# A change to a kernel

A Trainium2 kernel in raw Bass. Each change is traced through the code before it is run; then its result is given, and at the end why.

## The inputs

The reference program's inputs, by name, type and shape:

~~~text
x: float32 [4, 128, 64, 64]
L0_conv_g_w: float32 [64, 128]
L0_conv_g_b: float32 [64]
L0_conv_theta_w: float32 [64, 128]
L0_conv_theta_b: float32 [64]
L0_conv_phi_w: float32 [64, 128]
L0_conv_phi_b: float32 [64]
L0_conv_W_w: float32 [128, 64]
L0_conv_W_b: float32 [128]
L1_conv_Wq: float32 [128, 128]
L1_conv_bq: float32 [128]
L1_conv_Wk: float32 [128, 128]
L1_conv_bk: float32 [128]
L1_conv_Wv: float32 [128, 128]
L1_conv_bv: float32 [128]
~~~

## The kernel

This version passes the check below. Parts that the changes do not touch are left out, as marked.

~~~python
from contextlib import ExitStack
import concourse.bass as bass
from concourse import mybir
ALU = mybir.AluOpType
ACT = mybir.ActivationFunctionType
AX = mybir.AxisListType
F32 = mybir.dt.float32
F32R = mybir.dt.float32r
P = 128
QB = 512
KT = 128
TPG = 2
GC = TPG * QB
SUB = QB // P
# ... lines 15 to 18 left out
HI_SLOTS = (2, 3, 0, 1)
LAG = 3
BATCH = 2
# ... lines 22 to 32 stand in the diff
TAKE_AT = 3
FOLD_AT = {None: (None, None), 0: (1, 1), 1: (3, 2)}
DEN_AT = 5
RDEN_AT, RDEN_AT_PAIRS = 8, 9
OUT_AT, OUT_AT_PAIRS = 10, 11
# ... lines 38 to 42 left out
NEXT_Q_AT, NEXT_Q_AT_PAIRS = 14, 15
DIAG_AT = 14
ROW_AT = 15
K_LO_AT = 12
V_LO_AT = 13
WHOLE_CHUNK = 1
WHOLE = (2, 3)
HALVED = tuple(s for s in range(16) if s not in WHOLE)
# ... lines 51 to 56 stand in the diff
        self.t, self.layer, self.b, self.keys = t, layer, b, keys
        self.prev, self.prev_nth, self.prev_b = prev, prev_nth, prev_b
        self.prepares, self.made, self.made_keys = prepares, made, made_keys
        self.prepared_before, self.nxt = prepared_before, nxt
        self.opening, self.late_values = opening, late_values
class Step:
    def __init__(self, stage, i, i_known, blocks):
        self.stage, self.layer, self.b, self.i, self.i_known = stage, stage.layer, stage.b, i, i_known
        self.parity = i_known % 2
        self.g = stage.t * blocks + i
        self.nth = self.b * blocks + i
        self.opens = i_known == 0
        self.prev = stage.prev if self.opens else self.layer
        self.prev_nth = stage.prev_nth if self.opens else self.nth - 1
        self.prev_b = stage.prev_b if self.opens else self.b
        self.prev_i = blocks - 1 if self.opens else i - 1
        last = i_known == blocks - 1
        self.nxt = self.layer if not last else stage.nxt[0] if stage.nxt else None
        self.nxt_b = self.b if not last else stage.nxt[1] if stage.nxt else None
# ... lines 76 to 83 stand in the diff
            self.next_q = (self.layer, self.b, i + 2)
        elif stage.nxt:
            self.next_q = (stage.nxt[0], stage.nxt[1], i_known + 2 - blocks)
# ... lines 87 to 89 left out
def build(nc, x, consts, out):
    B, C, N = x.shape
    IC = P // 2
    assert C == P and 2 * IC == P and N % (2 * QB) == 0
    BLOCKS = N // QB
    TILES = N // KT
    GROUPS = TILES // TPG
    PIECES = SUB * BLOCKS
    PAIRS = PIECES // 2
# ... lines 99 to 105 stand in the diff
    SCALES = (1.0, float(C) ** -0.5)
    X_PARTS = 4
    pieces = [(t, c) for c in range(BLOCKS) for t in range(SUB)]
    pairs = [(t, c) for c in range(BLOCKS // 2) for t in range(SUB)]
    with ExitStack() as ctx:
        def sb(name, shape, dt=F32):
            return ctx.enter_context(nc.sbuf_tensor(name, shape, dt))
        def sem(name):
            return ctx.enter_context(nc.semaphore(name))
        mid = nc.dram_tensor("mid", [B, C, N], F32, kind="Internal").ap()
        scores = ctx.enter_context(nc.psum_tensor("scores", [P, 2, GC], F32))
        rough = ctx.enter_context(nc.psum_tensor("rough", [P, GC], F32))
        acc_out = ctx.enter_context(nc.psum_tensor("acc_out", [P, 2, QB], F32))
        query_max = rough[:, 0:SUB]
        keys_a = [sb(f"keys_a{n}", [P, N], F32R) for n in range(2)]
# ... lines 121 to 132 left out
        qry_a = sb("qry_a", [P, 2, QB], F32R)
        qry_b = sb("qry_b", [P, 2, QB], F32R)
        whole = sb("whole", [P, QB])
        probs_at = nc.sbuf_base
        probs = sb("probs", [P, P_BUFS, GC])
        sb("p_hi_tail", [P, len(HI_SLOTS) - SHARED_BUFS, GC], F32R)
        p_hi = nc.alloc_sbuf_tensor_at("p_hi", [P, len(HI_SLOTS), GC], F32R,
# ... lines 140 to 146 stand in the diff
        total = sb("total", [P, QB])
        o_sb = sb("o_sb", [P, QB])
        rparts = sb("rparts", [P, 2, SUB], F32R)
        rdiag = sb("rdiag", [P, 2, QB], F32R)
        result = sb("result", [P, QB])
        const_sb = sb("const_sb", [P, sum(w for _, w in CONST_PARTS)])
        part, at = {}, 0
        for name, width in CONST_PARTS:
            part[name] = const_sb[:, at:at + width]
            at += width
# ... lines 157 to 163 left out
        TH_B, PHI_B, OUT_B, Q_B, K_B, V_B, K_S = (vec[:, i:i + 1] for i in range(7))
# ... lines 165 to 180 left out
        p_q, h_q, l_q = sem("p_q"), sem("h_q"), sem("l_q")
        p_phi, h_phi, l_phi = sem("p_phi"), sem("h_phi"), sem("l_phi")
        p_g, h_g = sem("p_g"), sem("h_g")
        h_k, l_k = sem("h_k"), sem("l_k")
# ... lines 185 to 190 stand in the diff
        s_qmax = sem("s_qmax")
        s_diag = sem("s_diag")
        s_row = sem("s_row")
# ... lines 194 to 203 left out
        s_fold = sem("s_fold")
        s_seed = sem("s_seed")
        s_sent = [sem(f"s_sent_{n}") for n in range(TPG)]
# ... lines 207 to 217 left out
        def cols(t, i, n=QB):
            return t[:, bass.ds(i * n, n)] if not isinstance(i, int) else t[:, i * n:(i + 1) * n]
# ... lines 220 to 223 left out
        def held(c):
            return cols((g_vals, hold)[c // 4], c % 4)
        def rd(ap):
            return ap.bitcast(F32)
# ... lines 228 to 232 left out
        def run_all(eng, block):
            last = BLOCKS - 1
            run_stage(eng, Stage(0, 0, 0, keys=0, prepares="phi", made=1, made_keys=1, nxt=(0, 1, 1), opening=True), block)
            run_stage(eng, Stage(1, 0, 1, keys=1, prev=0, prev_nth=last, prev_b=0, prepares="kv", made=0,
                                 made_keys=0, prepared_before="phi", nxt=(1, 0, 0)), block)
            for b in range(B - 2):
                run_stage(eng, Stage(2 * b + 2, 1, b, keys=0, prev=0, prev_nth=(b + 1) * BLOCKS + last, prev_b=b + 1,
                                     prepares="phi", made=b + 2, made_keys=1, prepared_before="kv",
                                     nxt=(0, b + 2, 1)), block)
                run_stage(eng, Stage(2 * b + 3, 0, b + 2, keys=1, prev=1, prev_nth=b * BLOCKS + last,
                                     prev_b=b, prepares="kv", made=b + 1, made_keys=0, prepared_before="phi",
                                     nxt=(1, b + 1, 0)), block)
            run_stage(eng, Stage(2 * B - 2, 1, B - 2, keys=0, prev=0, prev_nth=(B - 1) * BLOCKS + last, prev_b=B - 1,
                                 prepares="late", made=B - 1, made_keys=1, prepared_before="kv",
                                 nxt=(1, B - 1, 1)), block)
            run_stage(eng, Stage(2 * B - 1, 1, B - 1, keys=1, prev=1, prev_nth=(B - 2) * BLOCKS + last, prev_b=B - 2,
# ... lines 249 to 253 left out
        def used(g, s):
            return g * GROUPS + s + 1 + P_BUFS
        def added(nth, s):
            return nth * ADDS + max(ADDED_0.index(s), 1) + P_BUFS
        def joined(nth):
            return nth * ADDS + ADDS + P_BUFS
        def sent_0(nth, s):
            return 16 * (nth * len(SENT_0) + SENT_0.index(s) + 1)
        def summed_0(eng, nth, s):
            if s == SEED_0:
                eng.wait_ge(s_copied, 16 * nth + 16)
            elif s in SENT_0:
# ... lines 266 to 270 left out
        def sent(nth, s):
            return 16 * (nth * len(SENT) // TPG + (s - SENT[0]) // TPG + 1)
# ... lines 273 to 276 left out
        def whole_of(g, s):
            return g * GROUPS + s + 3
        def summed(eng, nth, s):
            if s < 2 * SEEDS:
                eng.wait_ge(s_seed, seeded(nth, s))
            else:
                eng.wait_ge(s_sent[s % TPG], sent(nth, s))
        def probs_free_0(eng, st, s):
# ... lines 285 to 287 left out
            elif st.prev == 0:
                eng.wait_ge(s_used, used(st.g - 1, s + P_BUFS))
                summed_0(eng, st.prev_nth, s + P_BUFS)
            elif st.prev == 1 and s < SHARP_BUFS:
                eng.wait_ge(s_p_lo, halved(st.prev_nth, GROUPS - SHARP_BUFS + s))
                summed(eng, st.prev_nth, GROUPS - SHARP_BUFS + s)
            elif st.prev == 1:
                eng.wait_ge(s_used, used(st.g - 1, s + P_BUFS))
        def probs_free_1(eng, st, s):
            if s >= SHARP_BUFS or st.prev == 1:
                nth, g, last = st.nth, st.g, s - SHARP_BUFS
                if last < 0:
                    nth, g, last = st.prev_nth, st.g - 1, last + GROUPS
# ... lines 301 to 303 left out
                    eng.wait_ge(s_p_lo, halved(nth, last))
                summed(eng, nth, last)
            else:
# ... lines 307 to 317 stand in the diff
            if layer == 0:
                eng.wait_ge(s_plus, added(nth, GROUPS - 1))
# ... lines 320 to 323 left out
            else:
                eng.wait_ge(s_sent[0], sent(nth, GROUPS - 2))
                eng.wait_ge(s_sent[1], sent(nth, GROUPS - 1))
# ... lines 327 to 330 left out
            eng.tensor_tensor(total[:], *halves, ALU.add).then_inc(s_fold, 1)
        def add(eng, st, s):
            if s in ADDED_0[1:]:
                eng.wait_ge(s_whole, whole_of(st.g, s))
# ... lines 335 to 340 stand in the diff
                eng.wait_ge(s_plus, added(st.nth, ADDED_0[ADDED_0.index(s) - 1]))
                eng.tensor_tensor(sums[:], sums[:], probs[:, slot(st, s)], ALU.add).then_inc(s_plus, 1)
# ... lines 343 to 349 stand in the diff
            return cols(rough, m % 2)
        rough_pair = rough[:].rearrange("p (h c) -> p h c", c=QB)
        pair_banks = (rough_pair, acc_out[:])
        def half(h):
            return slice(h * IC, (h + 1) * IC)
        def tiles_of_half(src, h):
            return src.rearrange("p (a h k) -> p a h k", h=TPG, k=KT)[:, :, h]
# ... lines 357 to 363 stand in the diff
            early = sum(w for _, w in CONST_PARTS[:FIRST_CONSTS])
            sp.dma_start(const_sb[:, 0:early], consts[:, 0:early]).then_inc(s_const, 16)
            for k in range(X_PARTS):
                sp.dma_start(probs[:, k], cols(x[0], k, GC)).then_inc(s_x0[k], 16)
                if k == 1:
                    sp.dma_start(const_sb[:, early:], consts[:, early:]).then_inc(s_late_const, 16)
            def load_q(g, layer, b, i):
# ... lines 371 to 374 left out
                sp.dma_start(x_q[:], cols(image((x, mid)[layer], b), i)).then_inc(s_xq, 16)
            def load_residual(g, layer, b, i):
                sp.wait_ge(s_done, g + 2)
                settle(sp)
                sp.dma_start(x_res[:], cols(image((x, mid)[layer], b), i)).then_inc(s_xres, 16)
            def store_mid(b, i):
                settle(sp)
                sp.dma_start(cols(image(mid, b), i), mid_new[:]).then_inc(s_mid, 16)
            def store_out(b, i):
                settle(sp)
                sp.dma_start(cols(image(out, b), i), result[:]).then_inc(s_stored, 16)
            def load_kv(st, layer, c):
# ... lines 387 to 389 left out
                sp.dma_start(x_kv[:], cols(image((x, mid)[layer], st.stage.made), c)).then_inc(s_xkv, 16)
# ... lines 391 to 396 left out
            def load_prep(st):
                kind, made = st.stage.prepares, st.stage.made
                if kind is None:
                    return
                if st.stage.opening:
                    if st.opens:
                        sp.wait_ge(l_phi, BLOCKS + 1)
                        load_kv(st, 0, 0)
                    elif st.i_known < BLOCKS - 1:
                        phi_read(BLOCKS + st.i + 1)
                        load_kv(st, 0, st.i + 1)
                else:
                    if not st.opens:
                        (phi_read if kind == "phi" else kv_read)(made * BLOCKS + st.i)
                    elif st.stage.prepared_before == "kv":
# ... lines 412 to 415 left out
            def copy_probs(st):
                sp.wait_ge(s_whole, whole_of(st.g, SEED_0))
                if st.prev == 0:
                    sp.wait_ge(s_plus, joined(st.prev_nth))
                elif st.prev == 1:
                    sp.wait_ge(s_fold, st.g)
                settle(sp)
                sp.dma_start(sent_sums[:, 0], probs[:, slot(st, SEED_0)]).then_inc(s_copied, 16)
            def block_program(st):
                load_prep(st)
                if st.next_q:
                    load_q(st.g + 2, *st.next_q)
                if st.layer == 0:
                    copy_probs(st)
                if st.prev is not None:
                    sp.wait_ge(s_done, st.g + 2)
                    if st.prev == 1:
# ... lines 433 to 436 left out
                if st.stage.opening and st.opens:
# ... lines 438 to 446 left out
        def _(pe):
            mm = nc.tensor.matmul
            def project(place, w, src, done):
                mm(place, w, src, start=True, stop=True).then_inc(done, 1)
            def project_halves(place, src):
                for h in range(TPG):
                    last = mm(place[half(h), 0:HALF].rearrange("p (a k) -> p a k", k=KT), wt_phi[:, half(h)],
                              tiles_of_half(src, h), start=True, stop=True)
                last.then_inc(p_phi, 1)
            def project_keys(place, w, src, done):
                width = w.shape[1]
                for k in range(TPC):
                    last = mm(place[:, k * width:(k + 1) * width], src[:, k * KT:(k + 1) * KT], w,
                              start=True, stop=True)
                last.then_inc(done, 1)
            def next_queries(g, layer, place):
                pe.wait_ge(s_xq, 16 * g)
                project(place, (wt_theta, wt_q)[layer], x_q[:], p_q)
# ... lines 465 to 470 stand in the diff
                    last = mm(places[:, h], qry_a[half(h), parity, t * P:(t + 1) * P], cols(keys, c)[half(h)],
                              start=True, stop=True)
                last.then_inc(s_rough, 1)
            def shift_row(g, parity):
                pe.wait_ge(s_diag, g + 1)
                pe.wait_ge(s_done, g + 1)
                mm(acc_out[:, parity], ones_r[:], diag[:, parity], start=True, stop=True).then_inc(s_row, 1)
            def score_group(st, s, between=None):
                if st.layer == 1 and s >= 2:
                    pe.wait_ge(s_shifted, shifted(st.nth, s - 2))
                elif s < 2 and st.prev == 1:
# ... lines 482 to 488 stand in the diff
                hi, lo = keys_a[st.stage.keys], keys_b[st.stage.keys]
                g, parity = st.g, st.parity
                qa, qb = qry_a[:, parity], qry_b[:, parity]
                if st.layer == 0:
                    k = slice(s * KT, (s + 1) * KT)
                    products = [(hi[:, k], qa), (lo[:, k], qa), (hi[:, k], qb)]
                    if s not in st.moved:
                        products.append((share[:], shift_rows[:, parity]))
                    for n, (keys, qry) in enumerate(products):
                        if s == 0 and n == 2:
                            pe.wait_ge(l_q, g + 1)
                        if n == 3 and between is not None:
                            between()
                        if s == 0 and n == 3:
                            pe.wait_ge(s_row_sb, g + 1)
                        for h in range(TPG):
                            last = mm(scores[:, s % 2, h * QB:(h + 1) * QB], keys[half(h)], qry[half(h)],
                                      start=n == 0, stop=n == len(products) - 1)
                    last.then_inc(s_scores, 1)
                    if s in st.moved and between is not None:
                        between()
                    return
                for h in range(TPG):
                    k = slice((s * TPG + h) * KT, (s * TPG + h + 1) * KT)
                    place = scores[:, s % 2, h * QB:(h + 1) * QB]
                    if h == 1 and between is not None:
                        between()
                    mm(place, hi[:, k], qa, start=True, stop=False)
                    mm(place, lo[:, k], qa, start=False, stop=False)
                    if s == 0 and h == 0:
                        pe.wait_ge(l_q, g + 1)
                    last = mm(place, hi[:, k], qb, start=False, stop=True)
                last.then_inc(s_scores, 1)
            def halved_values(b, first_block, g, nth, parity, s):
# ... lines 523 to 525 left out
                if first_block:
                    pe.wait_ge(l_v, v_lows(b, s // TPG))
                pe.wait_ge(s_p_lo, halved(nth, s))
                for h in range(TPG):
                    k = slice((s % TPG * TPG + h) * KT, (s % TPG * TPG + h + 1) * KT)
                    hi, lo = v_hi[:, v_chunk(s // TPG), k], v_lo[:, v_chunk(s // TPG), k]
                    at = slice(h * QB, (h + 1) * QB)
                    tile = s * TPG + h
                    mm(acc_out[:, parity], hi, hi_part(s)[:, at], start=tile == 0, stop=False)
                    mm(acc_out[:, parity], hi, p_lo[:, s % len(HI_SLOTS), at], start=False, stop=False)
                    last = mm(acc_out[:, parity], lo, hi_part(s)[:, at], start=False, stop=tile == TILES - 1)
                last.then_inc(s_used, 1)
            def value_batch(vals, g, parity, first):
# ... lines 539 to 541 left out
                for s in range(first, first + BATCH):
                    pe.wait_ge(s_whole, whole_of(g, s))
                    for h in range(TPG):
                        p = probs[:, SLOTS_0[s % P_BUFS], h * QB:(h + 1) * QB]
                        last = mm(acc_out[h * IC:(h + 1) * IC, parity], cols(vals, s * TPG + h, IC), p,
                                  start=s == 0, stop=s == GROUPS - 1)
                    last.then_inc(s_used, 1)
            def value_group(st, s):
                pe.wait_ge(s_whole, whole_of(st.g, s))
                for h in range(TPG):
                    p = probs[:, slot(st, s), h * QB:(h + 1) * QB]
                    last = mm(acc_out[:, st.parity], cols(v_vals, s % TPG * TPG + h, KT), p,
                              start=False, stop=False)
                last.then_inc(s_used, 1)
            def values(st, s):
# ... lines 557 to 567 left out
                if s > BATCH and s % BATCH == BATCH_AT and st.layer == 0:
                    value_batch(g_first if st.stage.opening else g_vals, st.g, st.parity, s - BATCH - BATCH_AT)
            def denominators(g, parity):
                pe.wait_ge(s_y, g + 1)
                pe.wait_ge(s_fold, g + 1)
                for t in range(SUB):
                    last = mm(acc_out[:, parity, 2 * t:2 * t + 2], total[:, t * P:(t + 1) * P], ones[:, 0:2],
                              start=True, stop=True)
                last.then_inc(s_den, 1)
            def reciprocal_rows(g, parity):
                pe.wait_ge(s_rdiag, 2 * g + 2)
                mm(acc_out[:, parity], ones_r[:], rdiag[:, 0], start=True, stop=False)
                mm(acc_out[:, parity], ones_r[:], rdiag[:, 1], start=False, stop=True).then_inc(s_rden, 1)
            def out_projection(g, parity):
                pe.wait_ge(s_norm, g + 1)
                mm(acc_out[:, parity], wt_out, o_sb[:], start=True, stop=True).then_inc(s_wy, 1)
            def small_products():
                pe.wait_ge(s_late_const, 16)
                mm(rough[:, QB:QB + 2], wk, ones[:, 0:2], start=True, stop=True)
                mm(rough[:, QB + 2:QB + 4], wt_out, g_bias, start=True, stop=True).then_inc(s_small, 1)
            def busy(n):
                for _ in range(n):
                    mm(scores[:, 0, 0:QB], ones[:], total[:], start=True, stop=True)
            def first_phi(c):
                if c >= 2:
                    pe.wait_ge(h_phi, c - 1)
# ... lines 594 to 600 left out
            def first_pair(m):
# ... lines 602 to 604 left out
                if t == 0:
                    pe.wait_ge(h_phi, 2 * c + 2)
                if m >= 2:
                    pe.wait_ge(s_reduced, m)
                rough_of_pair(keys_a[0], 0, pairs[m], pair_banks[m % 2])
# ... lines 610 to 617 left out
            for m in range(PAIRS):
# ... lines 619 to 622 left out
                elif kind == "g":
                    first_g(c)
                else:
                    pe.wait_ge(h_phi, BLOCKS)
# ... lines 627 to 629 left out
            pe.wait_ge(s_reduced, PAIRS + 1)
            next_queries(1, 0, rough[:, 0:QB])
            small_products()
            pe.wait_ge(s_ones, 1)
# ... lines 634 to 641 stand in the diff
                def piece():
                    nonlocal m
                    t, c = pieces[m]
                    if m == 0:
# ... lines 646 to 655 stand in the diff
                    t, c = pairs[m]
                    if m == 0:
                        pe.wait_ge(h_q, st.g + 2)
                        pe.wait_ge(l_q, st.g + 2)
                        if st.prev is None:
                            pe.wait_ge(s_diag, st.g + 1)
                    if t == 0 and st.new_keys:
                        pe.wait_ge(h_phi, st.nxt_b * BLOCKS + 2 * c + 2)
                    pe.wait_ge(s_reduced, rough_until(st.g) + m + 1)
                    rough_of_pair(keys_a[st.nxt_keys], 1 - st.parity, pairs[m], rough_pair)
                    m += 1
# ... lines 667 to 670 left out
                def project_g(c):
                    pe.wait_ge(h_phi, stage.made * BLOCKS + c + 1)
                    project_keys(free_bank, wt_g, x_kv[:], p_g)
                for s in range(GROUPS):
                    if s == 0 and st.opens and st.layer == 0 and st.prev is not None:
                        pe.wait_ge(h_g, (st.b + 1) * BLOCKS)
# ... lines 677 to 693 stand in the diff
                        if stage.prepares == "kv":
                            pe.wait_ge(h_v, stage.made * BLOCKS + st.i + 1)
                            if st.i != WHOLE_CHUNK:
                                pe.wait_ge(l_v, v_lows(stage.made, st.i))
                        if stage.opening and st.i_known < BLOCKS - 1:
                            pe.wait_ge(h_g, BLOCKS + st.i + 2)
                        if stage.prepares == "phi" and not stage.opening:
                            pe.wait_ge(h_g, stage.made * BLOCKS + st.i + 1)
# ... lines 702 to 719 stand in the diff
                    if st.layer == 0 and at[s] == 3:
                        piece()
                    if stage.opening and st.opens:
# ... lines 723 to 726 left out
                    if stage.prepares == "phi" and not (stage.opening and st.new_keys):
                        c, n = (st.i + 1, st.i + 1) if stage.opening else (st.i, st.g)
                        if s == PHI_AT[st.prev or 0]:
                            project_phi(c, n)
                        if s == G_AT[st.prev or 0]:
                            project_g(c)
                    if s == V_AT and stage.prepares in ("kv", "late"):
                        pe.wait_ge(s_xkv, 16 * st.g + 16)
                        pe.wait_ge(s_done, st.g + 2)
# ... lines 736 to 742 stand in the diff
                    for s in range(GROUPS - LAG, GROUPS):
                        halved_values(st.b, False, st.g, st.nth, st.parity, s)
                    denominators(st.g, st.parity)
# ... lines 746 to 748 left out
        def _(act):
            def copy(dst, src, bias=None, scale=1.0):
                if bias is None:
                    return nc.scalar.activation(dst, src, ACT.Copy)
                return nc.scalar.activation(dst, src, ACT.Identity, bias=bias, scale=scale)
            def scaled(dst, src, scale):
                return nc.scalar.activation(dst, src, ACT.Copy, scale=scale)
# ... lines 756 to 761 stand in the diff
                copy(cols(keys_a[keys], c, HALF), src[:, 0:HALF], PHI_B).then_inc(h_phi, 1)
            def take_g(n, vals, c, src):
                act.wait_ge(p_g, n + 1)
                copy(cols(vals, c, TPC * IC), src[:, 0:TPC * IC]).then_inc(h_g, 1)
            def make_k(n, keys, c, src):
                act.wait_ge(l_k, n + 1)
                copy(cols(keys_a[keys], c), src, K_B, K_S).then_inc(s_k_hi, 1)
                copy(whole[:], src, K_B, K_S).then_inc(h_k, 1)
            def take_v(n, c, src):
                act.wait_ge(p_v, n + 1)
                copy(v_vals[:] if c == WHOLE_CHUNK else v_hi[:, v_chunk(c)], src).then_inc(h_v, 1)
            def hold_v(n, c, src):
                act.wait_ge(p_v, n + 1)
                copy(held(c), src).then_inc(h_hold, 1)
            def move_v(g, c):
                act.wait_ge(s_used, used(g, TPG * c + 1))
                act.wait_ge(h_hold, c + 1)
                copy(v_vals[:] if c == WHOLE_CHUNK else v_hi[:, v_chunk(c)], held(c)).then_inc(h_v, 1)
            def shift_to_row(g, parity):
                act.wait_ge(s_row, g + 1)
                copy(shift_rows[:, parity], acc_out[:, parity]).then_inc(s_row_sb, 1)
            def reciprocal_diag(g, part):
                act.wait_ge(s_rparts, 2 * g + part + 1)
                for t in range(SUB):
                    last = scaled(rdiag[:, part, t * P:(t + 1) * P], idt, rd(rparts[:, part, t:t + 1]))
                last.then_inc(s_rdiag, 1)
            def take_output(g, parity):
                act.wait_ge(s_used, (g + 1) * GROUPS + P_BUFS)
                act.wait_ge(s_done, g + 2)
                copy(o_sb[:], acc_out[:, parity]).then_inc(s_y, 1)
            def probs_shifted(st, s):
                act.wait_ge(s_shifted, shifted(st.nth, s))
                place = probs[:, slot(st, s)]
                if s in HALVED:
                    ahead = len(HI_SLOTS)
                    act.wait_ge(s_used, used(st.g, s - ahead) if s >= ahead else used(st.g - 1, s + GROUPS - ahead))
                    if st.prev == 0 and HI_SLOTS[s % ahead] < SHARED_BUFS and s < P_BUFS:
                        act.wait_ge(s_plus, added(st.prev_nth, GROUPS - SHARED_BUFS + HI_SLOTS[s % ahead]))
                    nc.scalar.activation(hi_part(s), place, ACT.Exp, scale=SCALES[1])
                nc.scalar.activation(place, place, ACT.Exp, scale=SCALES[1]).then_inc(s_whole, 1)
            def probs_moved(st, s):
                act.wait_ge(s_moved, moved_until(st.g, s))
                place = probs[:, slot(st, s)]
                nc.scalar.activation(place, place, ACT.Exp, scale=SCALES[0]).then_inc(s_whole, 1)
            def probs_direct(st, s):
                act.wait_ge(s_scores, st.g * GROUPS + s + 1)
# ... lines 808 to 814 left out
            for kind, n in (("phi", 0), ("phi", 1)) + BEHIND_FIRST:
# ... lines 816 to 819 left out
                elif kind == "g":
                    act.wait_ge(p_g, n + 1)
                    copy(cols(g_first, n, TPC * IC).rearrange("p (a k) -> p a k", k=IC),
                         scores[:, n % 2, QB:GC].rearrange("p (a k) -> p a k", k=P)[:, :, IC:P]).then_inc(h_g, 1)
            shift_to_row(0, 0)
            take_q_hi(1, 0, 1, rough[:, 0:QB])
            act.wait_ge(s_vec, 2)
            def block_program(st):
                free_bank = acc_out[:, 1 - st.parity]
                stage = st.stage
                def prepare_phi(c, s, phi_at, g_at):
                    n = stage.made * BLOCKS + c
                    if s == phi_at + 1:
                        act.wait_ge(l_phi, n + 1)
                        if st.opens and not stage.opening:
# ... lines 835 to 838 left out
                def prepare_k(s):
                    if s == K_AT:
                        act.wait_ge(s_xkv, 16 * st.g + 16)
                        if st.opens and stage.prepares == "kv":
# ... lines 843 to 864 stand in the diff
                    if st.layer == 1:
                        probs_shifted(st, s)
                    if s in (DEN_AT + 1, DEN_AT + 2) and st.prev is not None:
                        reciprocal_diag(st.g - 1, s - DEN_AT - 1)
                    if stage.opening and st.opens:
                        prepare_phi(0, s, OPEN_PHI_AT, OPEN_G_AT)
                    if stage.prepares == "phi" and not (stage.opening and st.new_keys):
                        prepare_phi(st.i + 1 if stage.opening else st.i, s, PHI_AT[st.prev or 0], G_AT[st.prev or 0])
# ... lines 873 to 878 left out
                    if stage.prepares == "late" and st.new_keys and s in MOVES_AT[0]:
                        move_v(st.g, MOVES_AT[0][s])
                    if stage.late_values and st.opens and s in MOVES_AT[1]:
# ... lines 882 to 888 left out
        def _(dve):
            def reduce_piece(n, piece, src):
                t, c = piece
                dve.wait_ge(s_rough, n + 1)
                nc.vector.reduce_max(piece_max[:, t, c:c + 1], src, AX.X).then_inc(s_reduced, 1)
            def reduce_pair(n, pair, src):
                t, c = pair
                dve.wait_ge(s_rough, n + 1)
                nc.vector.reduce_max(piece_max[:, t, TPG * c:TPG * (c + 1)], src, AX.X).then_inc(s_reduced, 1)
            def split_q(g, layer, parity, src):
                dve.wait_ge(h_q, g + 1)
                nc.vector.scalar_tensor_tensor(out=qry_b[:, parity], in0=src, scalar=(TH_B, Q_B)[layer],
                                               in1=rd(qry_a[:, parity]), op0=ALU.add,
                                               op1=ALU.subtract).then_inc(l_q, 1)
            def shift(g, parity):
                dve.wait_ge(s_reduced, rough_until(g) + 1)
# ... lines 905 to 910 left out
            def shift_scores(st, s):
                dve.wait_ge(s_scores, st.g * GROUPS + s + 1)
                probs_free_1(dve, st, s)
                dve.wait_ge(s_row_sb, st.g + 1)
                nc.vector.tensor_tensor(
                    probs[:, slot(st, s)].rearrange("p (h c) -> p h c", c=QB),
                    scores[:, s % 2].rearrange("p (h c) -> p h c", c=QB),
                    rd(shift_rows[:, st.parity]).unsqueeze(1).to_broadcast([P, TPG, QB]), ALU.add).then_inc(s_shifted, 1)
            def move_scores(st, s):
                dve.wait_ge(s_scores, st.g * GROUPS + s + 1)
                probs_free_0(dve, st, s)
                dve.wait_ge(s_row_sb, st.g + 1)
                nc.vector.tensor_tensor(
                    probs[:, slot(st, s)].rearrange("p (h c) -> p h c", c=QB),
                    scores[:, s % 2].rearrange("p (h c) -> p h c", c=QB),
                    rd(shift_rows[:, st.parity]).unsqueeze(1).to_broadcast([P, TPG, QB]), ALU.add).then_inc(s_moved, 1)
            def split_v(n, c, src):
                dve.wait_ge(h_v, n + 1)
                nc.vector.tensor_tensor(v_lo[:, v_chunk(c)], src, rd(v_hi[:, v_chunk(c)]),
                                        ALU.subtract).then_inc(l_v, 1)
            def reciprocals(g, parity):
# ... lines 932 to 938 left out
                nc.vector.tensor_tensor(rparts[:, 1], rcol, rd(rparts[:, 0]), ALU.subtract).then_inc(s_rparts, 1)
# ... lines 940 to 946 left out
            def finish(layer, g, nth, parity):
                dve.wait_ge(s_xres, 16 * g + 16)
                if layer == 0:
                    dve.wait_ge(s_wy, nth + 1)
                    dve.wait_ge(s_mid, 16 * nth + 32)
                    src, dst, bias = acc_out[:, parity], mid_new[:], OUT_B
                else:
                    dve.wait_ge(s_norm, g + 1)
                    dve.wait_ge(s_stored, 16 * nth + 16)
                    src, dst, bias = acc_out[:, parity], result[:], V_B
                nc.vector.scalar_tensor_tensor(out=dst, in0=src, scalar=bias, in1=x_res[:],
# ... lines 958 to 968 left out
            for m, pair in enumerate(pairs):
                reduce_pair(m, pair, pair_banks[m % 2])
# ... lines 971 to 976 left out
            nc.vector.tensor_copy(K_S, rough[:, QB:QB + 1]).then_inc(s_vec, 1)
            nc.vector.tensor_tensor(OUT_B, rough[:, QB + 2:QB + 3], vec[:, 7:8], ALU.add).then_inc(s_vec, 1)
# ... lines 979 to 986 stand in the diff
                    if s in places:
                        reduce_pair(rough_until(st.g) + m, pairs[m], rough_pair)
                        m += 1
                for s in range(GROUPS):
                    if st.prev is not None:
# ... lines 992 to 996 left out
                    reduce(mid, s)
                    if st.prev is not None and s == FINISH_AT[st.prev]:
                        finish(*before(st))
                    if s == DIAG_AT and st.nxt is not None:
                        shift(st.g + 1, 1 - st.parity)
                    if st.layer == 1 and at[s] == 3:
# ... lines 1003 to 1009 stand in the diff
                    for _ in range(min(at[s], 2)):
                        reduce_piece(rough_until(st.g) + m, pieces[m], two_banks(m))
                        m += 1
                    if st.layer == 0 and at[s] == 3:
# ... lines 1014 to 1020 stand in the diff
                    reduce(behind_values, s)
                if st.next_q:
                    split_q(st.g + 2, st.next_q[0], st.parity, two_banks(1))
# ... lines 1024 to 1030 left out
        def _(pool):
            def lo_part(dst, w, hi, done):
                nc.gpsimd.tensor_tensor(dst, w, rd(hi), ALU.subtract).then_inc(done, 1)
            def split_phi(n, keys, c, buf):
                pool.wait_ge(h_phi, n + 1)
                lo_part(cols(keys_b[keys], c, HALF), buf[:, 0:HALF], cols(keys_a[keys], c, HALF), l_phi)
            def split_k(n, keys, c):
                pool.wait_ge(h_k, n + 1)
                lo_part(cols(keys_b[keys], c), whole[:], cols(keys_a[keys], c), l_k)
# ... lines 1040 to 1045 left out
            def seed(st, s):
                pool.wait_ge(s_whole, whole_of(st.g, s + 1))
                if st.prev is not None:
                    pool.wait_ge(s_fold, st.g)
                nc.gpsimd.tensor_tensor(sent_sums[:, s // 2], probs[:, slot(st, s)], probs[:, slot(st, s + 1)],
                                        ALU.add).then_inc(s_seed, 1)
            def send_0(st, s):
# ... lines 1053 to 1055 left out
                else:
                    pool.wait_ge(s_sent_0, sent_0(st.nth, SENT_0[SENT_0.index(s) - 1]))
                settle(pool)
                nc.gpsimd.dma_start(sent_sums[:, 0], probs[:, slot(st, s)], accum_op=ALU.add).then_inc(s_sent_0, 16)
            def send(st, s):
                pool.wait_ge(s_whole, whole_of(st.g, s))
                if s - TPG not in SENT:
                    pool.wait_ge(s_seed, seeded(st.nth, 2 * (s - SENT[0])))
                else:
                    pool.wait_ge(s_sent[s % TPG], sent(st.nth, s - TPG))
                settle(pool)
                nc.gpsimd.dma_start(sent_sums[:, s % TPG], probs[:, slot(st, s)],
                                    accum_op=ALU.add).then_inc(s_sent[s % TPG], 16)
# ... lines 1069 to 1077 stand in the diff
                    if s == FOLD_AT[st.prev][st.layer]:
                        layer, g, nth, _ = before(st)
                        fold(pool, layer, g, nth)
                    if st.layer == 0 and s in SENT_0:
                        send_0(st, s)
                    elif st.layer == 0:
# ... lines 1084 to 1090 left out
                    if stage.opening and st.opens and s == OPEN_PHI_AT + 1:
                        split_phi(BLOCKS, stage.made_keys, 0, whole)
                    if s == PHI_AT[st.prev or 0] + 1 and stage.prepares == "phi" and not (stage.opening and st.new_keys):
# ... lines 1094 to 1097 left out
                    if stage.prepares == "late" and st.new_keys and s - 1 in MOVES_AT[0]:
# ... lines 1099 to 1139 left out
~~~

## The check

Each version is built for the chip and then run in the instruction-level simulator with its race detector on. The run must end, and the outputs must be finite and agree with the reference within bounds. A version can fail by a data race, a semaphore race, a deadlock, NaN or inf, wrong values, a read of memory that it has not written, or a refusal by the build. The simulator fills memory that was never written with NaN and refuses most reads of bytes that still belong to an earlier tile.

## Change 1, to the kernel above

~~~diff
--- before.py
+++ after.py
@@ -22,11 +22,12 @@
 BATCH_AT = 1
 PIECES_AT = [[3 if s in three else 2 if s < 14 else 0 for s in range(16)]
              for three in ((6, 8, 10, 12), (7, 8, 10, 12))]
-PAIRS_AT = (((5, 11), (0, 3, 5, 7, 9, 11, 13), (1, 3, 5, 7, 9, 11, 13)),
-            ((), tuple(range(14)), (12, 13)))
+PAIRS_AT = ((5, 11), (0, 3, 5, 7, 9, 11, 13), (1, 3, 5, 7, 9, 11, 13))
+PAIRS_BEHIND_1 = ((5, 10), PAIRS_AT[1], PAIRS_AT[2])
 BEHIND_FIRST = (("g", 0), ("phi", 2), ("phi", 3), ("g", 1), ("phi", 4), ("phi", 5), ("g", 2), ("g", 3),
                 ("phi", 6), ("phi", 7), ("g", 4), ("g", 5), ("g", 6), ("g", 7), ("busy", 1), ("busy", 2))
 MOVED = (0, 1, 2, 5, 7, 9, 14, 15)
+MOVED_LAST = (0, 1, 5, 7, 9, 11, 13)
 SEED_0 = 0
 SENT_0 = (4, 8, 12)
 ADDED_0 = (1, 2, 3, 5, 6, 7, 9, 10, 11, 13, 14, 15)
@@ -51,6 +52,7 @@
 SEEDS = 2
 SEED_AT = {2: 0, 3: 2}
 SENT = tuple(range(4, 16))
+ZERO_AT = 14
 class Stage:
     def __init__(self, t, layer, b, keys, prev=None, prev_nth=None, prev_b=None, prepares=None, made=None,
                  made_keys=None, prepared_before=None, nxt=None, opening=False, late_values=False):
@@ -76,8 +78,10 @@
         self.nxt_keys = stage.keys if not last else stage.nxt[2] if stage.nxt else None
         self.new_keys = last
         self.ends = self.nxt is None
-        self.by_pair = self.nxt == 0
-        self.moved = MOVED if self.layer == 0 and self.by_pair and self.prev != 1 else ()
+        self.by_pair = self.nxt == 0 and self.layer == 0
+        self.by_piece = self.nxt is not None and not self.by_pair
+        self.padded = self.nxt == 0 and self.layer == 1
+        self.moved = MOVED if self.by_pair else MOVED_LAST if self.layer == 0 else ()
         self.groups_before = 2 * blocks * (i_known + (blocks if stage.late_values else 0))
         self.next_q = None
         if i_known < blocks - 2:
@@ -99,7 +103,7 @@
     HALF = QB // 2
     assert all(GROUPS == len(a) and sum(a) == PIECES for a in PIECES_AT)
     assert BLOCKS == 8 and LAG == 3 and GROUPS == 2 * P_BUFS
-    assert all(sum(len(a) for a in places) == PAIRS for places in PAIRS_AT)
+    assert all(sum(len(a) for a in places) == PAIRS for places in (PAIRS_AT, PAIRS_BEHIND_1))
     ADDS = len(ADDED_0)
     assert sorted((SEED_0,) + SENT_0 + ADDED_0) == list(range(GROUPS))
     TPC = QB // KT
@@ -140,7 +144,9 @@
                                        offset=probs_at + (P_BUFS - SHARED_BUFS) * GC * 4)
         diag = sb("diag", [P, 2, QB], F32R)
         piece_max = sb("piece_max", [P, SUB, BLOCKS])
+        sums_at = nc.sbuf_base
         sums = sb("sums", [P, GC])
+        qry_pad = nc.alloc_sbuf_tensor_at("qry_pad", [P, TPG, QB], F32R, offset=sums_at)
         sent_sums = sb("sent_sums", [P, TPG, GC])
         shift_rows = sb("shift_rows", [P, 2, QB], F32R)
         share = sb("share", [P, KT], F32R)
@@ -185,6 +191,8 @@
         s_k_hi = sem("s_k_hi")
         p_v, h_v, l_v = sem("p_v"), sem("h_v"), sem("l_v")
         s_p_lo = sem("s_p_lo")
+        s_zero = sem("s_zero")
+        h_pad = sem("h_pad")
         s_settled = {nc.gpsimd: sem("s_settled_pool"), nc.sync: sem("s_settled_sp")}
         s_rough = sem("s_rough")
         s_reduced = sem("s_reduced")
@@ -307,11 +315,13 @@
                 last = P_BUFS + SLOTS_0.index(s)
                 eng.wait_ge(s_used, used(st.g - 1, last))
                 summed_0(eng, st.prev_nth, last)
-        def moves(g):
+        def moved_of(g):
             t, i = divmod(g, BLOCKS)
-            return layer_of(t) == 0 and not (t >= 3 and i == 0) and not (t >= 1 and i == BLOCKS - 1)
+            if layer_of(t) == 1:
+                return ()
+            return MOVED_LAST if t >= 1 and i == BLOCKS - 1 else MOVED
         def moved_until(g, s):
-            return len(MOVED) * sum(moves(n) for n in range(g)) + MOVED.index(s) + 1
+            return sum(len(moved_of(n)) for n in range(g)) + moved_of(g).index(s) + 1
         def shifted(nth, s):
             return nth * GROUPS + s + 1
         def fold(eng, layer, g, nth):
@@ -335,6 +345,8 @@
             if s == ADDED_0[1]:
                 if st.prev == 0:
                     eng.wait_ge(s_fold, st.g)
+                elif st.prev == 1:
+                    eng.wait_ge(s_rough, rough_until(st.g))
                 eng.tensor_tensor(sums[:], probs[:, slot(st, ADDED_0[0])], probs[:, slot(st, s)],
                                   ALU.add).then_inc(s_plus, 1)
             elif s in ADDED_0[2:]:
@@ -343,7 +355,9 @@
         def halved(nth, s):
             return nth * len(HALVED) + HALVED.index(s) + 1
         def rden_at(st):
-            return RDEN_AT_PAIRS if st.layer == 0 and st.by_pair and st.prev == 0 else RDEN_AT
+            return RDEN_AT_PAIRS if st.by_pair and st.prev == 0 else RDEN_AT
+        def pairs_at(st):
+            return ((), (), ()) if not st.by_pair else PAIRS_BEHIND_1 if st.prev == 1 else PAIRS_AT
         def before(st):
             return st.prev, st.g - 1, st.prev_nth, 1 - st.parity
         def two_banks(m):
@@ -357,7 +371,12 @@
         def layer_of(t):
             return 0 if t < 2 else 1 if t == 2 * B - 1 else 1 - t % 2
         def rough_until(g):
-            return sum((PAIRS, PIECES)[layer_of(n // BLOCKS)] for n in range(g + 1))
+            return sum((PAIRS, PIECES)[layer_of(n // BLOCKS) or padded_queries(n)] for n in range(g + 1))
+        def padded_queries(g):
+            t, i = divmod(g, BLOCKS)
+            return layer_of(t) == 0 and t >= 2 and i == 0
+        def pads_until(g):
+            return TPG * sum(padded_queries(n) for n in range(g + 1))
         block = ctx.enter_context(nc.Block())
         @block.sync
         def _(sp):
@@ -465,6 +484,10 @@
             def rough_piece(keys, parity, piece, place):
                 t, c = piece
                 mm(place, qry_a[:, parity, t * P:(t + 1) * P], cols(keys, c), start=True, stop=True).then_inc(s_rough, 1)
+            def padded_piece(keys, piece, place):
+                t, c = piece
+                mm(place, qry_pad[:, c % TPG, t * P:(t + 1) * P], cols(keys, c // TPG), start=True,
+                   stop=True).then_inc(s_rough, 1)
             def rough_of_pair(keys, parity, pair, places):
                 t, c = pair
                 for h in range(TPG):
@@ -482,7 +505,7 @@
                     pe.wait_ge(s_shifted, shifted(st.prev_nth, GROUPS + s - 2))
                 elif s - 2 in st.moved:
                     pe.wait_ge(s_moved, moved_until(st.g, s - 2))
-                elif s < 2 and st.prev == 0 and moves(st.g - 1) and GROUPS + s - 2 in MOVED:
+                elif s < 2 and st.prev == 0 and GROUPS + s - 2 in moved_of(st.g - 1):
                     pe.wait_ge(s_moved, moved_until(st.g - 1, GROUPS + s - 2))
                 else:
                     pe.wait_ge(s_whole, whole_of(st.g, s - 2))
@@ -634,8 +657,8 @@
             pe.wait_ge(h_g, BLOCKS)
             pe.wait_ge(l_phi, BLOCKS + 1)
             def block_program(st):
-                at = PIECES_AT[st.layer] if st.nxt == 1 else [0] * GROUPS
-                mid, before_values, behind_values = PAIRS_AT[st.layer] if st.by_pair else ((), (), ())
+                at = PIECES_AT[st.layer] if st.by_piece else [0] * GROUPS
+                mid, before_values, behind_values = pairs_at(st)
                 free_bank = acc_out[:, 1 - st.parity]
                 stage = st.stage
                 m = 0
@@ -646,10 +669,18 @@
                         pe.wait_ge(h_q, st.g + 2)
                     if m == 1:
                         pe.wait_ge(l_q, st.g + 2)
-                    if t == 0 and st.new_keys:
+                    if m == 0 and st.padded:
+                        pe.wait_ge(s_zero, pads_until(st.g + 1) // TPG)
+                        pe.wait_ge(h_pad, pads_until(st.g + 1))
+                    if t == 0 and st.padded:
+                        pe.wait_ge(h_phi, st.nxt_b * BLOCKS + c // TPG * TPG + 2)
+                    elif t == 0 and st.new_keys:
                         pe.wait_ge(s_k_hi, st.nxt_b * BLOCKS + c + 1)
                     pe.wait_ge(s_reduced, rough_until(st.g) + max(m, 1))
-                    rough_piece(keys_a[st.nxt_keys], 1 - st.parity, pieces[m], two_banks(m))
+                    if st.padded:
+                        padded_piece(keys_a[st.nxt_keys], pieces[m], two_banks(m))
+                    else:
+                        rough_piece(keys_a[st.nxt_keys], 1 - st.parity, pieces[m], two_banks(m))
                     m += 1
                 def pair():
                     nonlocal m
@@ -677,17 +708,15 @@
                         pe.wait_ge(l_phi, (st.b + 1) * BLOCKS + 1)
                     if s == 0 and st.opens and st.layer == 1:
                         pe.wait_ge(l_k, (st.b + 1) * BLOCKS + 1)
-                    pieces_first = st.layer == 0 and st.nxt == 1 and s > 0 and s % BATCH != BATCH_AT
+                    pieces_first = st.layer == 0 and st.by_piece and s > 0 and s % BATCH != BATCH_AT
                     if pieces_first:
                         for _ in range(min(at[s], 2)):
                             piece()
-                    score_group(st, s, pair if s in mid else piece if st.layer == 1 and at[s] == 3 and st.nxt == 1 else None)
-                    if st.nxt == 1 and not pieces_first:
+                    score_group(st, s, pair if s in mid else piece if st.layer == 1 and at[s] == 3 else None)
+                    if st.by_piece and not pieces_first:
                         for _ in range(min(at[s], 2)):
                             piece()
-                    if st.layer == 1 and s in before_values:
-                        pair()
-                    if st.by_pair and st.layer == 0 and s == NEXT_Q_AT_PAIRS and st.next_q:
+                    if st.by_pair and s == NEXT_Q_AT_PAIRS and st.next_q:
                         pe.wait_ge(s_reduced, rough_until(st.g + 1) + 1)
                         next_queries(st.g + 2, st.next_q[0], two_banks(1))
                     def row():
@@ -702,18 +731,18 @@
                         if stage.prepares == "late":
                             pe.wait_ge(h_hold, st.i + 1)
                         shift_row(st.g + 1, 1 - st.parity)
-                    if s == ROW_AT and st.nxt is not None and not st.moved:
+                    if s == ROW_AT and st.nxt is not None and not st.by_pair:
                         row()
                     if st.prev is not None:
                         layer, g, nth, parity = before(st)
                         if s == DEN_AT:
                             denominators(g, parity)
-                        if layer == 0 and s == (OUT_AT_PAIRS if st.layer == 0 and st.by_pair else OUT_AT):
+                        if layer == 0 and s == (OUT_AT_PAIRS if st.by_pair else OUT_AT):
                             out_projection(g, parity)
-                    if st.layer == 0 and s in before_values:
+                    if s in before_values:
                         pair()
                     values(st, s)
-                    if s == ROW_AT and st.moved:
+                    if s == ROW_AT and st.by_pair:
                         row()
                     if s == rden_at(st) and st.prev is not None:
                         reciprocal_rows(st.g - 1, 1 - st.parity)
@@ -736,7 +765,7 @@
                         project_keys(free_bank, wt_v, x_kv[:], p_v)
                     if s in behind_values:
                         pair()
-                    if s == NEXT_Q_AT and st.next_q and not (st.by_pair and st.layer == 0):
+                    if s == NEXT_Q_AT and st.next_q and not st.by_pair:
                         pe.wait_ge(s_reduced, rough_until(st.g + 1) + 1)
                         next_queries(st.g + 2, st.next_q[0], two_banks(1))
                 if st.ends:
@@ -756,6 +785,11 @@
             def take_q_hi(g, layer, parity, src):
                 act.wait_ge(p_q, g + 1)
                 copy(qry_a[:, parity], src, (TH_B, Q_B)[layer]).then_inc(h_q, 1)
+            def pad_q(g, parity):
+                act.wait_ge(s_zero, pads_until(g) // TPG)
+                act.wait_ge(h_q, g + 1)
+                for h in range(TPG):
+                    copy(qry_pad[half(h), h], rd(qry_a[half(h), parity])).then_inc(h_pad, 1)
             def take_phi(n, keys, c, src, buf):
                 act.wait_ge(p_phi, n + 1)
                 copy(buf[:, 0:HALF], src[:, 0:HALF], PHI_B)
@@ -843,22 +877,21 @@
                             act.wait_ge(l_phi, (stage.made + 2) * BLOCKS + 1)
                         make_k(stage.made * BLOCKS + st.i, stage.made_keys, st.i, x_kv[:])
                 for s in range(GROUPS):
-                    late_row = st.layer == 0 and st.by_pair
-                    if s == ROW_AT and st.nxt is not None and not late_row:
+                    if s == ROW_AT and st.nxt is not None and not st.by_pair:
                         shift_to_row(st.g + 1, 1 - st.parity)
                     if s == TAKE_AT and st.prev is not None:
                         layer, g, _, parity = before(st)
                         take_output(g, parity)
-                    if s in st.moved and s < GROUPS - 2:
+                    if s in st.moved and (s < GROUPS - 2 or not st.by_pair):
                         probs_moved(st, s)
                     elif st.layer == 0 and s not in st.moved:
                         probs_direct(st, s)
-                    if s == ROW_AT and late_row and not st.moved:
-                        shift_to_row(st.g + 1, 1 - st.parity)
                     if s == GROUPS - 1 and st.next_q:
                         act.wait_ge(s_scores, (st.g + 1) * GROUPS)
                         take_q_hi(st.g + 2, st.next_q[0], st.parity, two_banks(1))
-                    if s in st.moved and s == GROUPS - 1:
+                        if padded_queries(st.g + 2):
+                            pad_q(st.g + 2, st.parity)
+                    if st.by_pair and s == GROUPS - 1:
                         probs_moved(st, s - 1)
                         shift_to_row(st.g + 1, 1 - st.parity)
                         probs_moved(st, s)
@@ -979,8 +1012,8 @@
             dve.wait_ge(s_vec, 2)
             split_q(1, 0, 1, rough[:, 0:QB])
             def block_program(st):
-                at = PIECES_AT[st.layer] if st.nxt == 1 else [0] * GROUPS
-                mid, before_values, behind_values = PAIRS_AT[st.layer] if st.by_pair else ((), (), ())
+                at = PIECES_AT[st.layer] if st.by_piece else [0] * GROUPS
+                mid, before_values, behind_values = pairs_at(st)
                 m = 0
                 def reduce(places, s):
                     nonlocal m
@@ -1003,7 +1036,8 @@
                         reduce_piece(rough_until(st.g) + m, pieces[m], two_banks(m))
                         m += 1
                     behind_pair = s > 0 and s in before_values
-                    if s in st.moved and not behind_pair:
+                    behind_piece = st.by_piece and s % BATCH == BATCH_AT
+                    if s in st.moved and not behind_pair and not behind_piece:
                         move_scores(st, s)
                     if st.layer == 1:
                         shift_scores(st, s)
@@ -1014,7 +1048,7 @@
                         reduce_piece(rough_until(st.g) + m, pieces[m], two_banks(m))
                         m += 1
                     reduce(before_values, s)
-                    if s in st.moved and behind_pair:
+                    if s in st.moved and (behind_pair or behind_piece):
                         move_scores(st, s)
                     if s == V_LO_AT and st.stage.prepares == "kv" and st.i != WHOLE_CHUNK:
                         split_v(st.stage.made * BLOCKS + st.i, st.i, acc_out[:, 1 - st.parity])
@@ -1069,9 +1103,14 @@
             nc.gpsimd.memset(share[:].bitcast(F32), 1.0 / IC).then_inc(s_ones, 1)
             for c in range(BLOCKS):
                 split_phi(c, 0, c, (whole, x_kv)[c % 2])
+            def zero_pads(st):
+                pool.wait_ge(s_fold, st.g)
+                nc.gpsimd.memset(qry_pad[:].bitcast(F32), 0.0).then_inc(s_zero, 1)
             def block_program(st):
                 stage = st.stage
                 for s in range(GROUPS):
+                    if s == ZERO_AT and st.opens and st.layer == 1 and stage.nxt and stage.nxt[0] == 0:
+                        zero_pads(st)
                     if stage.late_values and st.opens and s - 1 in MOVES_AT[1]:
                         c = MOVES_AT[1][s - 1]
                         split_held(st.b * BLOCKS + c, c)
~~~

### Trace

1. Hunks in order:
 - Schedules: `PAIRS_AT` becomes one triple, and `PAIRS_BEHIND_1` and `MOVED_LAST` are new. `ZERO_AT = 14` is added.
 - `Step`: `by_pair` now needs layer 0, `by_piece` and `padded` are new, and `moved` is redefined.
 - The assert covers both pair schedules.
 - `qry_pad` [P,2,512] F32R is placed over `sums`. Semaphores `s_zero` and `h_pad` are new.
 - `moved_of`/`moved_until` replace `moves`. `add` gains an `s_rough` wait. `rough_until` counts padded blocks as 32 pieces.
 - PE: `padded_piece` on the `rough` banks, with waits on `s_zero`, `h_pad` and `h_phi`.
 - ACT: `pad_q`, and a new order for `probs_moved` and the row copy.
 - DVE: the place of `move_scores`. Pool: `zero_pads`.

2. Space and shape. `qry_pad` takes 2*512*4 = 4096 bytes per partition, and `sums` takes 1024*4 = 4096. The alias is exact and adds no bytes.

3. Who uses `sums` while the pad lives? Layer 0 writes it in `add`, and the layer-0 fold is its last reader. Printed layer-1 code (`seed`, `send`) touches `sent_sums` only. Part of `fold` is left out, but its printed layer-1 waits name only `s_sent`. The memset runs in block 0 of a layer-1 stage behind `pool.wait_ge(s_fold, st.g)`. For stage 2, g=16, so folds 0 to 15 are done, including block 15's, the last layer-0 one. That closes sums against the memset.

4. Memset to pad copies. Stage 2 has `nxt[0] == 0`, so `s_zero` becomes 1 in block 16. `padded_queries` holds for t=3, i=0, which is g=24. ACT runs `pad_q(24, ...)` in block 22, at s=15. `pads_until(24)` is 2, so the wait is `s_zero >= 1`. The copies write partitions 0:64 of slice 0 and 64:128 of slice 1, and the other halves stay zero. Source and destination partitions agree, both are SBUF, and ACT may write there. `h_pad` reaches 2. PE in block 23 waits `s_zero >= 1` and `h_pad >= 2` before m=0. Every byte of the pad is written before its first read. Each semaphore has one incrementing engine.

5. Pad to the next `sums` write. In block 24, `add` at s=2 has `st.prev == 1` and waits `s_rough >= rough_until(24)`. That total includes the 32 pieces issued in block 23, so the matmul reads are complete. The later adds chain on `s_plus`. Closed by the new `elif`.

6. Are the padded products the right ones? `project_halves` puts tiles of parity h on partitions `half(h)`, 256 columns per chunk. `cols(keys, c // TPG)` covers 512 columns, which is two chunks. `qry_pad[:, c % TPG]` is zero on the other half, so the 128-row contraction gives half c%2 only. c=0..7 covers the same eight half-pieces as the four pairs did, and `piece_max[:, t, c]` is filled completely. Values agree.

7. `rough_until` counts. For n=24, `0 or True` indexes PIECES. Block 23's PE and DVE both have `by_piece` true, and `PIECES_AT[1]` sums to 32. Each side takes the third piece first: PE inside `score_group`, DVE before `shift_scores`. Pieces alternate the two halves of `rough` behind `rough_until(st.g) + max(m, 1)`. Counts agree.

8. Does a padded piece wait for keys projected later by the same PE queue? Cumulative pieces for layer 1: 14 through s=6, 17 after s=7, 20 after s=8, 22 after s=9, 25 after s=10. Piece m=24 is (t=0, c=6). It is issued at s=10 right after the scores, and waits `h_phi >= nxt_b*8 + 8`, which is chunk 7. Chunk 7's phi is projected in this same block at `PHI_AT[1]`, further down the step. This works only when `PHI_AT[1]` is at most 9. The old schedule waited for that chunk at pair 12, in s=12, so it shows only 11 or less. The constant is left out. A value of 10 or 11 would deadlock, and nothing printed fixes it. If it is 9, ACT takes phi at s=10 after `probs_shifted(10)`. That needs scores 10 and DVE's first reduces, all issued before piece 24, so likely no cycle arises. The point stays open.

9. `moved_of` against `Step.moved`. Stage 0 block 7 goes to layer 0, so it is `by_pair` and MOVED, and `moved_of` gives MOVED for t=0. Blocks t>=1, i=7 of layer 0 all go to layer 1: MOVED_LAST on both sides. Block 24 (prev 1) is MOVED on both. The sums match.

10. Score banks. In the last layer-0 block, group 2 waits `s_moved` for group 0, and group 3 for group 1. Group 4 waits `s_whole` for group 2, which ACT reads directly. Entering layer 1 after MOVED_LAST, groups 14 and 15 are direct, so the final else waits `whole_of(st.g, -2)`, which is group 14 of the block before. Between MOVED blocks, groups 14 and 15 use `s_moved`. Closed.

11. `shift_rows` in the last layer-0 block: group 0 is moved, so its `s_row_sb` wait is not emitted, while group 2 reads the row. Group 2 first waits `s_moved` for group 0, and DVE's `move_scores(0)` had waited `s_row_sb >= g+1`. Ordered through that chain.

12. DVE order against PE in that block. At odd s PE issues scores and then two pieces, while DVE reduces two and then moves. The pieces need no moved(s), and score s+2 does. At s=0 scores come first on PE and the move comes first on DVE. At even s, PE puts pieces first and nothing above 0 is moved. No cycle.

13. Block 24 on DVE. `probs_free_0` for prev 1 waits `s_p_lo`, `s_sent` or `s_used` of the previous block. ACT made those waits before, and DVE already meets the same kinds in `probs_free_1` behind a layer-1 block. Some producers are left out, so this is not fully closed. The pair counts are 2+7+7 = 16, and mid at 10 is read by both engines from `pairs_at`.

14. ACT order. For `by_pair` blocks, groups 14 and 15 are held until s=15, with the row copy between them. `s_whole` is still incremented in group order. For MOVED_LAST the largest member is 13, and each is done in its own step. The padded layer-1 block takes the row at the start of s=15, and PE's `row()` precedes values there, since `by_pair` is false.

15. Reuse of `qry_a`: the pad copies read parity 0 of block 24's queries. The next write of that slot is ACT's own `take_q_hi` two blocks later, behind `s_scores`. PE issued the corresponding scores after waiting `h_pad`, so the read is over.

16. Weighing. The riskiest new access is `qry_pad` over `sums`. It is closed by `wait_ge(s_fold, st.g)` on one side and `wait_ge(s_rough, rough_until(st.g))` on the other. The printed lines show no race, wrong value or unwritten read. The main remaining route to failure is a deadlock at piece 24 if `PHI_AT[1]` exceeds 9, which the printed lines do not establish. The forecast is a pass, with that reservation.

Verdict before the run: it passes the check (chance of passing: 66 in 100).

### Result

The version passed the check. It also gave the right result on a Trainium2 chip.

## Why change 1 passed

A near version failed with a data race:

~~~text
PsumBankConflict: PSUM bank conflict (core 0): DVE READ(rough) and the earlier Activation READ(rough) both use PSUM bank 5, partitions 0-31, and nothing orders them: the earlier instruction is Activation instruction #806 and engine DVE is only synchronized with Activation instructions through #805.
Prior Instruction I-21027 : ACT Activation wait:S[s_zero]>=1 out=[dt.float32r@qry_pad_50_set:[[1024, 64], [1, 512]]] in=[dt.float32@rough_set+512:[[1024, 64], [1, 512]], dt.float32@const_sb_set+320:[[970, 64], [1, 1]], 1, 0] func=ActivationFunctionType.Identity  update:S[h_pad]++1
[cut]
~~~

From that version to this one:

~~~diff
--- before.py
+++ after.py
@@ -786,8 +786,9 @@
                 act.wait_ge(p_q, g + 1)
                 copy(qry_a[:, parity], src, (TH_B, Q_B)[layer]).then_inc(h_q, 1)
-            def pad_q(g, src):
+            def pad_q(g, parity):
                 act.wait_ge(s_zero, pads_until(g) // TPG)
+                act.wait_ge(h_q, g + 1)
                 for h in range(TPG):
-                    copy(qry_pad[half(h), h], src[half(h)], TH_B[half(h)]).then_inc(h_pad, 1)
+                    copy(qry_pad[half(h), h], rd(qry_a[half(h), parity])).then_inc(h_pad, 1)
             def take_phi(n, keys, c, src, buf):
                 act.wait_ge(p_phi, n + 1)
@@ -890,5 +891,5 @@
                         take_q_hi(st.g + 2, st.next_q[0], st.parity, two_banks(1))
                         if padded_queries(st.g + 2):
-                            pad_q(st.g + 2, two_banks(1))
+                            pad_q(st.g + 2, st.parity)
                     if st.by_pair and s == GROUPS - 1:
                         probs_moved(st, s - 1)
~~~

The easiest place to break is `pad_q`, added on ACT directly after `take_q_hi`. `take_q_hi` reads `two_banks(1)`, bank 5 in the message, and its `h_q` increment releases DVE's `split_q`, which reads the same bank.

The near version's `pad_q` read that bank again after the increment. The message says DVE is synchronized with Activation only through #805, while the pad read is #806. That fits: `dve.wait_ge(h_q, g + 1)` covers `take_q_hi` and nothing later; DVE's partner is likely `split_q`, since its instruction is not printed.

The passing line `copy(qry_pad[half(h), h], rd(qry_a[half(h), parity]))` reads SBUF, so ACT's last read of bank 5 for these queries is the one that `h_q` counts. `act.wait_ge(h_q, g + 1)` orders the copy behind the write of `qry_a`. The Trainium skill's VectorE page says that program order on one engine does not make a read after a write safe.

The deciding rule is in the message and in the skill's PSUM page: two engines on one bank and quadrant must be ordered, reads against reads included.

The alias over `sums` holds through `pool.wait_ge(s_fold, st.g)` before the memset and `eng.wait_ge(s_rough, rough_until(st.g))` before the next `add`.

The trace in hindsight. The forecast was right. Steps 3 to 5 decided it, with both ends of the alias closed by named waits. The trace is incomplete: step 4 checks partitions and memory of the pad copies, but never asks what orders their read of `qry_a` or whether bank 5 is touched after `h_q`, so the near version's risk goes unexamined. Step 8 rested on the left-out `PHI_AT`. Its recount holds: 22 pieces after s=9, and piece 24 at s=10 waiting for chunk 7. The result settles that no deadlock arises there. Step 13 rested on left-out producers, and the pass closes its doubt about a cycle or race for the simulated run.

To carry over. When an engine gains another read of a PSUM bank after the increment that releases a second engine to that bank, check that the second engine's wait covers the added read. If the read moves to an SBUF copy made by the same engine, check that a wait or an explicit drain orders it behind that write.
